# Start-up synchronisation of a scatter-add GNN kernel: which semaphore covers the accumulator's zero fill, and the index copies of the first turn

A Trainium2 kernel in raw Bass, reviewed for correctness before it was run.

## The reference

~~~python
import numpy as np
import jax
import jax.numpy as jnp
def _softmax(x, axis=-1):
    return jax.nn.softmax(x, axis=axis)
def _gelu(x):
    return jax.nn.gelu(x, approximate=True)
def _silu(x):
    return jax.nn.silu(x)
def _sigmoid(x):
    return jax.nn.sigmoid(x)
def _layernorm(x, axis=-1, eps=1e-05):
    m = jnp.mean(x, axis=axis, keepdims=True)
    v = jnp.var(x, axis=axis, keepdims=True)
    return (x - m) / jnp.sqrt(v + eps)
def _scatter_add(tgt, idx, src, axis=0):
    return tgt.at[idx].add(src)
def _segment_sum(src, seg, n):
    return jax.ops.segment_sum(src, seg, n)
kernel_name = 'mk_gnn_resnorm_d1_gnn_r8_4a25e2'
def setup_inputs(seed: int=0):
    np.random.seed(seed)
    _w = jnp.asarray
    def _rec_inputs():
        import jax
        import jax.numpy as jnp
        _gk = jax.random.key(seed)
        x = -0.0005121 + 1.001 * jax.random.normal(jax.random.fold_in(_gk, 1), (12500, 64), jnp.float32)
        src = jax.random.randint(jax.random.fold_in(_gk, 2), (400000,), 0, 12500, jnp.int32)
        dst = jnp.minimum((12500 * jax.random.uniform(jax.random.fold_in(_gk, 3), (400000,)) ** 2.0).astype(jnp.int32), 99999)
        _o = jnp.argsort(dst, stable=True)
        src = src[_o]
        dst = dst[_o]
        edge_attr_64 = -8.16379e-05 + 0.999858 * jax.random.normal(jax.random.fold_in(_gk, 12), (400000, 64), jnp.float32)
        return (x, src, dst, edge_attr_64)
    x, src, dst, edge_attr_64 = _rec_inputs()
    def _L0_gnn_setup():
        import jax, jax.numpy as jnp
        import numpy as np
        N_NODES = 6250
        N_EDGES = 200000
        HID = 64
        key = jax.random.key(seed)
        ks = jax.random.split(key, 8)
        node_feat = jax.random.normal(ks[0], (N_NODES, HID), dtype=jnp.float32)
        edge_feat = jax.random.normal(ks[1], (N_EDGES, HID), dtype=jnp.float32)
        src = jax.random.randint(ks[2], (N_EDGES,), 0, N_NODES, dtype=jnp.int32)
        dst = jax.random.randint(ks[3], (N_EDGES,), 0, N_NODES, dtype=jnp.int32)
        s1 = 1.0 / np.sqrt(HID)
        s2 = 1.0 / np.sqrt(2 * HID)
        W1 = jax.random.uniform(ks[4], (HID, 2 * HID), jnp.float32, -s1, s1)
        b1 = jax.random.uniform(ks[5], (2 * HID,), jnp.float32, -s1, s1)
        W2 = jax.random.uniform(ks[6], (2 * HID, HID), jnp.float32, -s2, s2)
        b2 = jax.random.uniform(ks[7], (HID,), jnp.float32, -s2, s2)
        return {'node_feat': node_feat, 'edge_feat': edge_feat, 'src': src, 'dst': dst, 'W1': W1, 'b1': b1, 'W2': W2, 'b2': b2}
    _L0_gnn_all = _L0_gnn_setup()
    _L0_gnn_in = {k: v for k, v in _L0_gnn_all.items() if k in ('W1', 'b1', 'W2', 'b2')}
    del _L0_gnn_all
    return {'x': x, 'src': src, 'dst': dst, 'edge_attr_64': edge_attr_64, 'L0_gnn_W1': _L0_gnn_in['W1'], 'L0_gnn_b1': _L0_gnn_in['b1'], 'L0_gnn_W2': _L0_gnn_in['W2'], 'L0_gnn_b2': _L0_gnn_in['b2']}
def reference(x, src, dst, edge_attr_64, L0_gnn_W1, L0_gnn_b1, L0_gnn_W2, L0_gnn_b2):
    import jax
    import jax.numpy as jnp
    def _L0_gnn_ref(node_feat, edge_feat, src, dst, W1, b1, W2, b2):
        import jax, jax.numpy as jnp
        import numpy as np
        N_NODES = 6250
        N_EDGES = 200000
        HID = 64
        msg = node_feat[src] + edge_feat
        agg = jax.ops.segment_sum(msg, dst, num_segments=node_feat.shape[0])
        h = jax.nn.relu(agg @ W1 + b1)
        return h @ W2 + b2
    x = _layernorm(x + _L0_gnn_ref(x, edge_attr_64, src, dst, L0_gnn_W1, L0_gnn_b1, L0_gnn_W2, L0_gnn_b2), axis=-1)
    return x
_drawn_inputs = setup_inputs
def setup_inputs(seed=0):
    import zlib
    import numpy as np
    out = dict(_drawn_inputs(seed))
    spreads = {}
    factors = {'L0_gnn_b1': 3.143}
    for name, (base, spread) in spreads.items():
        noise = np.random.default_rng([zlib.crc32(name.encode()), seed]).standard_normal(out[name].shape)
        drawn = base * np.exp(spread * noise) if base else spread * noise
        out[name] = jnp.asarray(drawn.astype(out[name].dtype))
    for name, factor in factors.items():
        out[name] = (out[name] * factor).astype(out[name].dtype)
    return out
~~~

## The kernel before

This version passed the check below.

~~~python
import numpy as np
from contextlib import ExitStack
import concourse.bass as bass
from concourse import mybir
P = 128
HALF_EPS = 1e-5
def build(nc, x, src, dst, edge_attr, w1, b1, w2, b2, out):
    f32, i32, bf16 = mybir.dt.float32, mybir.dt.int32, mybir.dt.bfloat16
    ALU, ACT, AX = mybir.AluOpType, mybir.ActivationFunctionType, mybir.AxisListType
    N, D = x.shape
    E = src.shape[0]
    HID = w1.shape[1]
    TILES = 5
    SLOTS = 5
    CHUNK = P * TILES
    NCH = E // CHUNK
    TURNS = NCH // SLOTS
    assert TILES == SLOTS and NCH * CHUNK == E and TURNS * SLOTS == NCH and TURNS <= P
    SHIFT = 6
    WIN = 1 << SHIFT
    NWIN = -(-N // WIN)
    NPAD = N + WIN
    NODE_P, NODE_I = 125, 4
    BLOCK = NODE_P * NODE_I
    NBLK = N // BLOCK
    BTURNS = NBLK // SLOTS
    assert NBLK * BLOCK == N and BTURNS * SLOTS == NBLK
    edge_v = edge_attr.rearrange("(c p j) f -> c p (j f)", p=P, j=TILES)
    src_v = src.rearrange("(t e) -> t e", t=TURNS)
    dst_v = dst.rearrange("(t e) -> t e", t=TURNS)
    x_v = x.rearrange("(b p i) f -> p b (i f)", p=NODE_P, i=NODE_I)
    out_v = out.rearrange("(b p i) f -> b p (i f)", p=NODE_P, i=NODE_I)
    row_dram = nc.dram_tensor("chunk_rows", (2, NCH), i32, kind="Internal").ap()
    with ExitStack() as ctx:
        def sb(name, shape, dt=f32):
            return ctx.enter_context(nc.sbuf_tensor(name, shape, dt))
        def sem(name):
            return ctx.enter_context(nc.semaphore(name))
        ident = sb("ident", [P, P])
        iota_row = sb("iota_row", [P, WIN])
        win_start = sb("win_start", [P, NWIN])
        dst_i = sb("dst_i", [TURNS, SLOTS * CHUNK], i32)
        src_i = sb("src_i", [TURNS, SLOTS * CHUNK], i32)
        src_f = sb("src_f", [TURNS, SLOTS * CHUNK])
        rel = sb("rel", [TURNS, SLOTS * CHUNK])
        least = sb("least", [TURNS, SLOTS])
        most = sb("most", [TURNS, SLOTS])
        span = sb("span", [TURNS, SLOTS])
        least_i = sb("least_i", [TURNS, SLOTS], i32)
        span_i = sb("span_i", [TURNS, SLOTS], i32)
        nwin_i = sb("nwin_i", [TURNS, SLOTS], i32)
        base_row = sb("base_row", [1, NCH], i32)
        nwin_row = sb("nwin_row", [1, NCH], i32)
        scan = [sb("scan0", [1, NCH]), sb("scan1", [1, NCH])]
        first_row = sb("first_row", [1, NCH + 1], i32)
        final_row = sb("final_row", [1, NCH], i32)
        rel_t = sb("rel_t", [P, NCH * TILES])
        idx_t = sb("idx_t", [P, NCH * TILES], i32)
        idx = [sb(f"idx{s}", [P, TILES], i32) for s in range(SLOTS)]
        msg = [sb(f"msg{s}", [P, TILES * D]) for s in range(SLOTS)]
        onehot = [sb(f"onehot{s}", [P, TILES * WIN]) for s in range(SLOTS)]
        agg = sb("agg", [D, NPAD])
        x_sb = sb("x_sb", [NODE_P, NBLK * NODE_I * D])
        w1_sb = sb("w1_sb", [D, HID])
        w2_sb = sb("w2_sb", [HID, D])
        b1_sb = sb("b1_sb", [HID, 1])
        b2_sb = sb("b2_sb", [1, D])
        ones = sb("ones", [1, NODE_P])
        eps = sb("eps", [NODE_P, 1])
        hid = [sb(f"hid{s}", [HID, BLOCK]) for s in range(2)]
        res = [sb(f"res{s}", [NODE_P, NODE_I, D]) for s in range(2)]
        cen = [sb(f"cen{s}", [NODE_P, NODE_I, D]) for s in range(2)]
        sq = [sb(f"sq{s}", [NODE_P, NODE_I, D]) for s in range(2)]
        tot = [sb(f"tot{s}", [NODE_P, NODE_I]) for s in range(2)]
        var = [sb(f"var{s}", [NODE_P, NODE_I]) for s in range(2)]
        std = [sb(f"std{s}", [NODE_P, NODE_I]) for s in range(2)]
        rstd = [sb(f"rstd{s}", [NODE_P, NODE_I]) for s in range(2)]
        outb = [sb(f"outb{s}", [NODE_P, NODE_I, D]) for s in range(2)]
        bank = [ctx.enter_context(nc.psum_tensor(f"bank{i}", [P, 512], f32)) for i in range(8)]
        iota_ps = bank[7][:, 0:WIN]
        win_ps = [bank[s][0:D, 0:WIN] for s in range(SLOTS)]
        src_ps = [bank[k][:, :].rearrange("p (k t) -> p k t", t=P) for k in (0, 1)]
        dst_ps = [bank[k][:, :].rearrange("p (k t) -> p k t", t=P) for k in (2, 3)]
        hid_ps = [bank[0][:, 0:BLOCK], bank[1][:, 0:BLOCK]]
        y_ps = [bank[2][0:NODE_P, 0:NODE_I * D], bank[3][0:NODE_P, 0:NODE_I * D]]
        consts_made = sem("consts_made")
        iota_ready = sem("iota_ready")
        dst_in = sem("dst_in")
        src_in = sem("src_in")
        dst_rel = sem("dst_rel")
        prep = sem("prep")
        rows_out = sem("rows_out")
        rows_in = sem("rows_in")
        rows_ready = sem("rows_ready")
        src_cast = sem("src_cast")
        src_turned = sem("src_turned")
        src_taken = sem("src_taken")
        dst_turned = sem("dst_turned")
        dst_taken = sem("dst_taken")
        scanned = sem("scanned")
        idx_ready = [sem(f"idx_ready{s}") for s in range(SLOTS)]
        edges_in = [sem(f"edges_in{s}") for s in range(SLOTS)]
        gathered = [sem(f"gathered{s}") for s in range(SLOTS)]
        onehot_ready = sem("onehot_ready")
        summed = sem("summed")
        added = sem("added")
        weights_in = sem("weights_in")
        x_in = sem("x_in")
        hid_summed = sem("hid_summed")
        hid_ready = sem("hid_ready")
        y_summed = sem("y_summed")
        res_ready = sem("res_ready")
        tot_ready = sem("tot_ready")
        cen_ready = sem("cen_ready")
        sq_ready = sem("sq_ready")
        rstd_ready = sem("rstd_ready")
        var_ready = sem("var_ready")
        std_ready = sem("std_ready")
        out_ready = sem("out_ready")
        stored = [sem("stored0"), sem("stored1")]
        block = ctx.enter_context(nc.Block())
        NTR = SLOTS * TILES
        GROUPS = [(k, min(4, NTR - k)) for k in range(0, NTR, 4)]
        @block.sync
        def _(sp):
            sp.dma_start(dst_i[:, :], dst_v).then_inc(dst_in, 16)
            sp.dma_start(src_i[:, :], src_v).then_inc(src_in, 16)
            sp.dma_start(w1_sb[:, :], w1).then_inc(weights_in, 16)
            sp.dma_start(w2_sb[:, :], w2).then_inc(weights_in, 16)
            sp.dma_start(b1_sb[:, :], b1.rearrange("(h o) -> h o", o=1)).then_inc(weights_in, 16)
            sp.dma_start(b2_sb[:, :], b2.rearrange("(o f) -> o f", o=1)).then_inc(weights_in, 16)
            sp.wait_ge(prep, 5)
            sp.dma_start(row_dram[0].rearrange("(t s) -> t s", s=SLOTS), least_i[:, :]).then_inc(rows_out, 16)
            sp.dma_start(row_dram[1].rearrange("(t s) -> t s", s=SLOTS), nwin_i[:, :]).then_inc(rows_out, 16)
            sp.wait_ge(rows_out, 32)
            sp.dma_start(base_row[:, :], row_dram[0:1, :]).then_inc(rows_in, 16)
            sp.dma_start(nwin_row[:, :], row_dram[1:2, :]).then_inc(rows_in, 16)
            for s in range(SLOTS):
                sp.dma_start(msg[s][:, :], edge_v[s]).then_inc(edges_in[s], 16)
            sp.dma_start(x_sb[:, :].rearrange("p (b k) -> p b k", b=NBLK), x_v).then_inc(x_in, 16)
            sp.wait_ge(rows_ready, 2)
            with sp.Fori(1, TURNS) as t:
                for s in range(SLOTS):
                    before = sp.value_load(first_row[0:1, bass.ds(t * SLOTS + (s - SLOTS + 1), 1)],
                                           min_val=0, max_val=NCH * NWIN)
                    sp.wait_ge(summed, before)
                    sp.dma_start(msg[s][:, :], edge_v[t * SLOTS + s]).then_inc(edges_in[s], 16)
            with sp.Fori(0, NBLK - 1, 2) as b:
                for k in range(2):
                    sp.wait_ge(out_ready, b + (k + 1))
                    sp.dma_start(out_v[b + k], outb[k][:, :, :].rearrange("p i f -> p (i f)")).then_inc(stored[k], 16)
            sp.wait_ge(out_ready, NBLK)
            sp.dma_start(out_v[NBLK - 1], outb[0][:, :, :].rearrange("p i f -> p (i f)")).then_inc(stored[0], 16)
            sp.wait_ge(stored[0], 16 * (NBLK // 2 + 1))
            sp.wait_ge(stored[1], 16 * (NBLK // 2))
        @block.gpsimd
        def _(pool):
            nc.gpsimd.memset(ident[:, :], 0.0).then_inc(consts_made, 1)
            nc.gpsimd.iota(iota_row[:, :], pattern=[[1, WIN]], base=0, channel_multiplier=0,
                           allow_small_or_imprecise_dtypes=True).then_inc(consts_made, 1)
            nc.gpsimd.iota(win_start[:, :], pattern=[[WIN, NWIN]], base=0, channel_multiplier=0,
                           allow_small_or_imprecise_dtypes=True).then_inc(consts_made, 1)
            nc.gpsimd.memset(ones[:, :], 1.0).then_inc(consts_made, 1)
            nc.gpsimd.memset(eps[:, :], HALF_EPS).then_inc(consts_made, 1)
            nc.gpsimd.memset(agg[:, :], 0.0).then_inc(consts_made, 1)
            pool.wait_ge(consts_made, 6)
            nc.gpsimd.affine_select(out=ident[:, :], in_=ident[:, :], compare_op=ALU.not_equal, fill=1.0, base=0,
                                    pattern=[[-1, P]], channel_multiplier=1).then_inc(consts_made, 1)
            with pool.Fori(16, 16 * TURNS + 1, 16) as due:
                for s in range(SLOTS):
                    pool.wait_ge(consts_made, 7)
                    pool.wait_ge(edges_in[s], due)
                    pool.wait_ge(idx_ready[s], due)
                    for j in range(TILES):
                        pool.indirect_dma_start(msg[s][:, j * D:(j + 1) * D], None, x,
                                                bass.IndirectOffsetOnAxis(ap=idx[s][:, j:j + 1], axis=0),
                                                compute_op=ALU.add).then_inc(gathered[s], 16)
        def tiles_of(flat):
            return flat[:, :].rearrange("t (s p j) -> t s j p", s=SLOTS, j=TILES)
        @block.scalar
        def _(act):
            act.wait_ge(src_in, 16)
            nc.scalar.copy(src_f[:, :], src_i[:, :]).then_inc(src_cast, 1)
            act.wait_ge(consts_made, 7)
            nc.scalar.copy(iota_ps, iota_row[:, :]).then_inc(iota_ready, 1)
            for g, (k, n) in enumerate(GROUPS):
                act.wait_ge(src_turned, g + 1)
                nc.scalar.copy(idx_t[:, :].rearrange("p (t k) -> p k t", k=NTR)[:, k:k + n, :],
                               src_ps[g % 2][:, 0:n, 0:TURNS]).then_inc(src_taken, 1)
            act.wait_ge(src_taken, len(GROUPS))
            with act.Fori(0, TURNS) as t:
                for s in range(SLOTS):
                    act.wait_ge(gathered[s], t * (16 * TILES))
                    nc.scalar.copy(idx[s][:, :],
                                   idx_t[:, bass.ds((t * SLOTS + s) * TILES, TILES)]).then_inc(idx_ready[s], 16)
            act.wait_ge(weights_in, 64)
            def relu(b, k, first=False):
                act.wait_ge(hid_summed, b + 1)
                if not first:
                    act.wait_ge(y_summed, b - 1)
                nc.scalar.activation(hid[k][:, :], hid_ps[k], ACT.Relu, bias=b1_sb[:, 0:1]).then_inc(hid_ready, 1)
            def root(b, k):
                act.wait_ge(var_ready, b + 1)
                nc.scalar.activation(std[k][:, :], var[k][:, :], ACT.Sqrt, bias=eps[:, 0:1],
                                     scale=1.0 / D).then_inc(std_ready, 1)
            relu(0, 0, True)
            relu(1, 1, True)
            with act.Fori(0, NBLK - 3, 2) as b:
                for k in range(2):
                    root(b + k, k)
                    relu(b + (k + 2), k)
            root(NBLK - 3, 0)
            relu(NBLK - 1, 0)
            root(NBLK - 2, 1)
            root(NBLK - 1, 0)
        @block.vector
        def _(dve):
            dve.wait_ge(dst_in, 16)
            chunks = dst_i[:, :].rearrange("t (s e) -> t s e", s=SLOTS)
            nc.vector.tensor_reduce(least[:, :], chunks, axis=AX.X, op=ALU.min).then_inc(prep, 1)
            nc.vector.tensor_reduce(most[:, :], chunks, axis=AX.X, op=ALU.max).then_inc(prep, 1)
            dve.wait_ge(prep, 2)
            nc.vector.tensor_copy(least_i[:, :], least[:, :]).then_inc(prep, 1)
            nc.vector.tensor_tensor(span_i[:, :], most[:, :], least[:, :], ALU.subtract).then_inc(prep, 1)
            dve.wait_ge(prep, 4)
            nc.vector.tensor_scalar(nwin_i[:, :], span_i[:, :], SHIFT, None, ALU.arith_shift_right).then_inc(prep, 1)
            nc.vector.tensor_tensor(rel[:, :].rearrange("t (s e) -> t s e", s=SLOTS), chunks,
                                    least[:, :].unsqueeze(2).broadcast_to([TURNS, SLOTS, CHUNK]),
                                    ALU.subtract).then_inc(dst_rel, 1)
            for g, (k, n) in enumerate(GROUPS):
                dve.wait_ge(dst_turned, g + 1)
                nc.vector.tensor_copy(rel_t[:, :].rearrange("p (t k) -> p k t", k=NTR)[:, k:k + n, :],
                                      dst_ps[g % 2][:, 0:n, 0:TURNS]).then_inc(dst_taken, 1)
            dve.wait_ge(rows_in, 32)
            nc.vector.tensor_scalar(scan[0][:, :], nwin_row[:, :], 1.0, None, ALU.add).then_inc(scanned, 1)
            steps, at = 1, 1
            while at < NCH:
                dve.wait_ge(scanned, steps)
                a, b = scan[(steps - 1) % 2], scan[steps % 2]
                nc.vector.tensor_copy(b[:, 0:at], a[:, 0:at])
                nc.vector.tensor_tensor(b[:, at:], a[:, at:], a[:, 0:NCH - at], ALU.add).then_inc(scanned, 1)
                steps, at = steps + 1, 2 * at
            dve.wait_ge(scanned, steps)
            nc.vector.memset(first_row[:, 0:1], 0)
            nc.vector.tensor_copy(first_row[:, 1:], scan[(steps - 1) % 2][:, :]).then_inc(rows_ready, 1)
            nc.vector.tensor_scalar(final_row[:, :], scan[(steps - 1) % 2][:, :], -1.0, None,
                                    ALU.add).then_inc(rows_ready, 1)
            dve.wait_ge(rows_ready, 2)
            dve.wait_ge(dst_taken, len(GROUPS))
            dve.wait_ge(iota_ready, 1)
            dve.wait_ge(consts_made, 7)
            def mark(c, s, w):
                return nc.vector.scalar_tensor_tensor(
                    out=onehot[s][:, :].rearrange("p (j n) -> p j n", j=TILES),
                    in0=iota_ps.unsqueeze(1).broadcast_to([P, TILES, WIN]), scalar=win_start[:, bass.ds(w, 1)],
                    in1=rel_t[:, bass.ds(c * TILES, TILES)].unsqueeze(2).broadcast_to([P, TILES, WIN]),
                    op0=ALU.add, op1=ALU.is_equal).then_inc(onehot_ready, 1)
            def add(s, base, w, v):
                dve.wait_ge(summed, v + 1)
                dve.wait_ge(added, v)
                at = agg[:, bass.ds((base + w * WIN).with_bounds(min_val=0, max_val=N - 1), WIN)]
                return nc.vector.tensor_tensor(at, at, win_ps[s], ALU.add).then_inc(added, 1)
            def chunk(t, s, pending):
                c = t * SLOTS + s
                first = dve.value_load(first_row[0:1, bass.ds(c, 1)], min_val=0, max_val=NCH * NWIN)
                final = dve.value_load(final_row[0:1, bass.ds(c, 1)], min_val=0, max_val=NCH * NWIN)
                base = dve.value_load(base_row[0:1, bass.ds(c, 1)], min_val=0, max_val=N - 1)
                mark(c, s, 0)
                if pending is not None:
                    add(*pending)
                with dve.If(first < final):
                    with dve.Fori(first, final) as v:
                        w = (v - first).with_bounds(min_val=0, max_val=NWIN - 2)
                        add(s, base, w, v)
                        mark(c, s, w + 1)
                return s, base, (final - first).with_bounds(min_val=0, max_val=NWIN - 1), final
            with dve.Fori(0, TURNS) as t:
                pending = None
                for s in range(SLOTS):
                    pending = chunk(t, s, pending)
                add(*pending)
            dve.wait_ge(x_in, 16)
            def residual(b, k):
                dve.wait_ge(y_summed, b + 1)
                xb = x_sb[:, bass.ds(b * (NODE_I * D), NODE_I * D)].rearrange("p (i f) -> p i f", i=NODE_I)
                nc.vector.tensor_tensor(res[k][:, :, :], y_ps[k].rearrange("p (i f) -> p i f", i=NODE_I), xb,
                                        ALU.add).then_inc(res_ready, 1)
                dve.wait_ge(res_ready, b + 1)
                nc.vector.tensor_reduce(tot[k][:, :], res[k][:, :, :], axis=AX.X, op=ALU.add).then_inc(tot_ready, 1)
                dve.wait_ge(tot_ready, b + 1)
                nc.vector.scalar_tensor_tensor(
                    out=cen[k][:, :, :], in0=tot[k][:, :].unsqueeze(2).broadcast_to([NODE_P, NODE_I, D]),
                    scalar=-1.0 / D, in1=res[k][:, :, :], op0=ALU.mult, op1=ALU.add).then_inc(cen_ready, 1)
                dve.wait_ge(cen_ready, b + 1)
                nc.vector.tensor_tensor(sq[k][:, :, :], cen[k][:, :, :], cen[k][:, :, :],
                                        ALU.mult).then_inc(sq_ready, 1)
                dve.wait_ge(sq_ready, b + 1)
                nc.vector.tensor_reduce(var[k][:, :], sq[k][:, :, :], axis=AX.X, op=ALU.add).then_inc(var_ready, 1)
            def scale(b, k, first=False):
                dve.wait_ge(std_ready, b + 1)
                nc.vector.reciprocal(rstd[k][:, :], std[k][:, :]).then_inc(rstd_ready, 1)
                dve.wait_ge(rstd_ready, b + 1)
                if not first:
                    dve.wait_ge(stored[k], (b - k) * 8)
                nc.vector.tensor_tensor(outb[k][:, :, :], cen[k][:, :, :],
                                        rstd[k][:, :].unsqueeze(2).broadcast_to([NODE_P, NODE_I, D]),
                                        ALU.mult).then_inc(out_ready, 1)
            residual(0, 0)
            residual(1, 1)
            scale(0, 0, True)
            residual(2, 0)
            scale(1, 1, True)
            residual(3, 1)
            with dve.Fori(2, NBLK - 3, 2) as b:
                for k in range(2):
                    scale(b + k, k)
                    residual(b + (k + 2), k)
            scale(NBLK - 3, 0)
            residual(NBLK - 1, 0)
            scale(NBLK - 2, 1)
            scale(NBLK - 1, 0)
        @block.tensor
        def _(pe):
            def turn(g, ps, flat, turned, taken):
                k, n = GROUPS[g]
                if g >= 2:
                    pe.wait_ge(taken, g - 1)
                for i in range(n):
                    s, j = divmod(k + i, TILES)
                    tr = nc.tensor.transpose(ps[g % 2][:, i, 0:TURNS], tiles_of(flat)[:, s, j, :],
                                             ident[0:TURNS, 0:TURNS])
                tr.then_inc(turned, 1)
            pe.wait_ge(src_cast, 1)
            pe.wait_ge(consts_made, 7)
            for g in range(len(GROUPS)):
                turn(g, src_ps, src_f, src_turned, src_taken)
                pe.wait_ge(dst_rel, 1)
                turn(g, dst_ps, rel, dst_turned, dst_taken)
            pe.wait_ge(src_taken, len(GROUPS))
            pe.wait_ge(dst_taken, len(GROUPS))
            pe.wait_ge(rows_ready, 2)
            with pe.Fori(16 * TILES, 16 * TILES * TURNS + 1, 16 * TILES) as due:
                for s in range(SLOTS):
                    c = (due // 16) + (s - TILES)
                    first = pe.value_load(first_row[0:1, bass.ds(c, 1)], min_val=0, max_val=NCH * NWIN)
                    after = pe.value_load(first_row[0:1, bass.ds(c + 1, 1)], min_val=1, max_val=NCH * NWIN)
                    pe.wait_ge(rows_ready, 2)
                    pe.wait_ge(gathered[s], due)
                    with pe.Fori(first, after) as v:
                        pe.wait_ge(onehot_ready, v + 1)
                        for j in range(TILES):
                            mm = nc.tensor.matmul(win_ps[s], msg[s][:, j * D:(j + 1) * D],
                                                  onehot[s][:, j * WIN:(j + 1) * WIN],
                                                  start=(j == 0), stop=(j == TILES - 1))
                        mm.then_inc(summed, 1)
            pe.wait_ge(weights_in, 64)
            total = pe.value_load(first_row[0:1, NCH:NCH + 1], min_val=0, max_val=NCH * NWIN)
            pe.wait_ge(added, total)
            def hidden(b, k, first=False):
                if not first:
                    pe.wait_ge(hid_ready, b - 1)
                nc.tensor.matmul(hid_ps[k], w1_sb[:, :], agg[:, bass.ds(b * BLOCK, BLOCK)],
                                 start=True, stop=True).then_inc(hid_summed, 1)
            def project(b, k, first=False):
                pe.wait_ge(hid_ready, b + 1)
                if not first:
                    pe.wait_ge(res_ready, b - 1)
                for i in range(NODE_I):
                    y = y_ps[k][:, i * D:(i + 1) * D]
                    nc.tensor.matmul(y, hid[k][:, i::NODE_I], w2_sb[:, :], start=True, stop=False)
                    mm = nc.tensor.matmul(y, ones[:, :], b2_sb[:, :], start=False, stop=True)
                mm.then_inc(y_summed, 1)
            hidden(0, 0, True)
            hidden(1, 1, True)
            project(0, 0, True)
            hidden(2, 0)
            project(1, 1, True)
            hidden(3, 1)
            with pe.Fori(2, NBLK - 3, 2) as b:
                for k in range(2):
                    project(b + k, k)
                    hidden(b + (k + 2), k)
            project(NBLK - 3, 0)
            hidden(NBLK - 1, 0)
            project(NBLK - 2, 1)
            project(NBLK - 1, 0)
INPUTS = ["x", "src", "dst", "edge_attr_64", "L0_gnn_W1", "L0_gnn_b1", "L0_gnn_W2", "L0_gnn_b2"]
def kernel(**inputs):
    import concourse.bacc as bacc
    from concourse.bass_utils import run_bass_kernel_spmd
    nc = bacc.Bacc("TRN2", target_bir_lowering=False, num_devices=1)
    arrays, args = {}, []
    for name in INPUTS:
        a = np.ascontiguousarray(inputs[name])
        arrays[f"in_{name}"] = a
        args.append(nc.dram_tensor(f"in_{name}", a.shape, mybir.dt.from_np(a.dtype), kind="ExternalInput").ap())
    shape = inputs["x"].shape
    args.append(nc.dram_tensor("out_nodes", shape, mybir.dt.float32, kind="ExternalOutput").ap())
    build(nc, *args)
    r = run_bass_kernel_spmd(nc, [arrays], core_ids=[0])
    return r.results[0]["out_nodes"]
~~~

## The change

The zero fill of `agg` now signals `added`, the semaphore that already serialises the accumulations into `agg`, so `consts_made` no longer counts the largest memset. `consts_made` then counts five constants plus the identity's `affine_select`, and every wait on `added` moves up by one. On the Scalar engine the first turn of index copies is peeled out of the loop, because it has no earlier gather to wait for.

~~~diff
--- before.py
+++ after.py
@@ -161,15 +161,15 @@
             nc.gpsimd.iota(win_start[:, :], pattern=[[WIN, NWIN]], base=0, channel_multiplier=0,
                            allow_small_or_imprecise_dtypes=True).then_inc(consts_made, 1)
             nc.gpsimd.memset(ones[:, :], 1.0).then_inc(consts_made, 1)
             nc.gpsimd.memset(eps[:, :], HALF_EPS).then_inc(consts_made, 1)
-            nc.gpsimd.memset(agg[:, :], 0.0).then_inc(consts_made, 1)
-            pool.wait_ge(consts_made, 6)
+            nc.gpsimd.memset(agg[:, :], 0.0).then_inc(added, 1)
+            pool.wait_ge(consts_made, 5)
             nc.gpsimd.affine_select(out=ident[:, :], in_=ident[:, :], compare_op=ALU.not_equal, fill=1.0, base=0,
                                     pattern=[[-1, P]], channel_multiplier=1).then_inc(consts_made, 1)
             with pool.Fori(16, 16 * TURNS + 1, 16) as due:
                 for s in range(SLOTS):
-                    pool.wait_ge(consts_made, 7)
+                    pool.wait_ge(consts_made, 6)
                     pool.wait_ge(edges_in[s], due)
                     pool.wait_ge(idx_ready[s], due)
                     for j in range(TILES):
                         pool.indirect_dma_start(msg[s][:, j * D:(j + 1) * D], None, x,
@@ -180,16 +180,18 @@
         @block.scalar
         def _(act):
             act.wait_ge(src_in, 16)
             nc.scalar.copy(src_f[:, :], src_i[:, :]).then_inc(src_cast, 1)
-            act.wait_ge(consts_made, 7)
+            act.wait_ge(consts_made, 6)
             nc.scalar.copy(iota_ps, iota_row[:, :]).then_inc(iota_ready, 1)
             for g, (k, n) in enumerate(GROUPS):
                 act.wait_ge(src_turned, g + 1)
                 nc.scalar.copy(idx_t[:, :].rearrange("p (t k) -> p k t", k=NTR)[:, k:k + n, :],
                                src_ps[g % 2][:, 0:n, 0:TURNS]).then_inc(src_taken, 1)
             act.wait_ge(src_taken, len(GROUPS))
-            with act.Fori(0, TURNS) as t:
+            for s in range(SLOTS):
+                nc.scalar.copy(idx[s][:, :], idx_t[:, s * TILES:(s + 1) * TILES]).then_inc(idx_ready[s], 16)
+            with act.Fori(1, TURNS) as t:
                 for s in range(SLOTS):
                     act.wait_ge(gathered[s], t * (16 * TILES))
                     nc.scalar.copy(idx[s][:, :],
                                    idx_t[:, bass.ds((t * SLOTS + s) * TILES, TILES)]).then_inc(idx_ready[s], 16)
@@ -247,18 +249,18 @@
                                     ALU.add).then_inc(rows_ready, 1)
             dve.wait_ge(rows_ready, 2)
             dve.wait_ge(dst_taken, len(GROUPS))
             dve.wait_ge(iota_ready, 1)
-            dve.wait_ge(consts_made, 7)
+            dve.wait_ge(consts_made, 6)
             def mark(c, s, w):
                 return nc.vector.scalar_tensor_tensor(
                     out=onehot[s][:, :].rearrange("p (j n) -> p j n", j=TILES),
                     in0=iota_ps.unsqueeze(1).broadcast_to([P, TILES, WIN]), scalar=win_start[:, bass.ds(w, 1)],
                     in1=rel_t[:, bass.ds(c * TILES, TILES)].unsqueeze(2).broadcast_to([P, TILES, WIN]),
                     op0=ALU.add, op1=ALU.is_equal).then_inc(onehot_ready, 1)
             def add(s, base, w, v):
                 dve.wait_ge(summed, v + 1)
-                dve.wait_ge(added, v)
+                dve.wait_ge(added, v + 1)
                 at = agg[:, bass.ds((base + w * WIN).with_bounds(min_val=0, max_val=N - 1), WIN)]
                 return nc.vector.tensor_tensor(at, at, win_ps[s], ALU.add).then_inc(added, 1)
             def chunk(t, s, pending):
                 c = t * SLOTS + s
@@ -330,9 +332,9 @@
                     tr = nc.tensor.transpose(ps[g % 2][:, i, 0:TURNS], tiles_of(flat)[:, s, j, :],
                                              ident[0:TURNS, 0:TURNS])
                 tr.then_inc(turned, 1)
             pe.wait_ge(src_cast, 1)
-            pe.wait_ge(consts_made, 7)
+            pe.wait_ge(consts_made, 6)
             for g in range(len(GROUPS)):
                 turn(g, src_ps, src_f, src_turned, src_taken)
                 pe.wait_ge(dst_rel, 1)
                 turn(g, dst_ps, rel, dst_turned, dst_taken)
@@ -354,9 +356,9 @@
                                                   start=(j == 0), stop=(j == TILES - 1))
                         mm.then_inc(summed, 1)
             pe.wait_ge(weights_in, 64)
             total = pe.value_load(first_row[0:1, NCH:NCH + 1], min_val=0, max_val=NCH * NWIN)
-            pe.wait_ge(added, total)
+            pe.wait_ge(added, total + 1)
             def hidden(b, k, first=False):
                 if not first:
                     pe.wait_ge(hid_ready, b - 1)
                 nc.tensor.matmul(hid_ps[k], w1_sb[:, :], agg[:, bass.ds(b * BLOCK, BLOCK)],
~~~

## The check

The check is the build for the chip, then a run in the instruction-level simulator with its race detector on. The run must end, and the outputs must be finite and agree with the reference within bounds. The ways it can end:

A. it passes
B. a data race: two accesses to the same memory (SBUF, PSUM or DRAM) that nothing orders, a PSUM bank conflict among them
C. a semaphore race: a wait that different increments can meet, or an increment or clear that is not ordered with a wait and can change what the wait sees
D. deadlock or hang: instructions wait on each other for ever, whether the build finds the cycle, the simulator stops, or the run times out
E. NaN or inf turns up in an output or on the way
F. wrong values: finite, but they differ from the reference by more than the check allows
G. a read of memory that was never written or still holds another tile's data, or an access out of bounds
H. the build refuses the kernel: no space, an operand or instruction that the hardware rules do not allow, or a check of the builder such as low-precision accumulation
I. the chip stops the program with an error

## The review, before the run

**`consts_made`.** Pool now raises it for `ident`, `iota_row`, `win_start`, `ones` and `eps`, which makes 5. It then waits for 5, and `affine_select` makes 6. The sixth increment is issued only after that wait, so 5 needs all five fills. All four later waits (Pool loop, ACT, DVE, PE) were lowered from 7 to 6. A leftover 7 would hang, and none remains. A wait for 6 still covers `ident` and `ones` for PE, `iota_row` and `eps` for ACT, and `win_start` for DVE. Safe.

**`agg`, the place that deserves the least trust.** The writers are the Pool memset and the DVE `add`, which also reads it; the other reader is PE in `hidden`. The old order of memset before add came from `dve.wait_ge(consts_made, 7)`; that wait is now for 6, and the memset no longer raises `consts_made`. The replacement is `dve.wait_ge(added, v + 1)`.
- At v = 0 the wait is for 1. No DVE add has been issued yet, so only the memset can supply that 1. The first add is therefore ordered behind the fill.
- At v = k the wait is for k + 1, with the memset and adds 0..k-1 as the only increments issued. All of them are needed, so no subset can satisfy it.
- The fill covers all of `[D, NPAD]`, and a window starts at N-1 at most, so it ends inside NPAD. No read of unwritten bytes.

`added` now has two raising engines, which is the shape where a semaphore race could hide. Here every DVE increment follows, in DVE's own stream, a wait that already needs the Pool increment. No two increments compete.

**PE's final wait.** A chunk makes `final - first + 1` = nwin + 1 adds. `first_row[NCH]` is the inclusive scan of nwin + 1, so there are `total` adds plus one memset. `pe.wait_ge(added, total + 1)` is met exactly when everything has landed. Leaving it at `total` would have let PE read before the last add; it was changed.

**Pipeline within DVE.** Add v still waits for add v-1, now at count v + 1. Overlapping windows of neighbouring chunks remain serialised. `summed` is untouched, and so is the SP reload guard that uses it.

**Pool order.** The `agg` memset may be in flight while `affine_select` is queued, but the two touch different tensors. The gathers write `msg` and read `idx`, never `agg`. Taking the fill out of the count that the Pool loop waits for exposes nothing.

**Index copies.**
- The peeled copies write `idx[s]` from `idx_t[:, s*5 : s*5+5]`, which equals the old t = 0 slice.
- They follow `act.wait_ge(src_taken, len(GROUPS))`, so `idx_t` is complete.
- Each raises `idx_ready[s]` by 16. The loop over t = 1..124 brings it to 16·125 = 2000.
- Pool waits for 16, 32, ..., 2000, so the counts match.
- At t = 1 the copy waits for `gathered[s]` ≥ 80, which is five DMAs of 16. Turn 0 has then finished reading `idx[s]`.
- The last slice starts at (124·5+4)·5 = 3120 and ends at 3125 = NCH·TILES. In bounds.

**Deadlock.** The memset waits for nothing. DVE can reach its first add without PE needing `added` early. The first gathers need edges, indices and `consts_made` 6, and each has a source outside the cycle.

**Build.** `v + 1` was already used for `summed`, and `total + 1` is the same kind of register expression. There is no new buffer, dtype or bank use.

**Numerics, PSUM and tail.** The matmul groups, bank reuse after `src_taken`/`dst_taken`, the layer norm and the stores are unchanged from a version that passed.

The remaining doubt is only whether the detector dislikes one semaphore raised by two engines even when the raises are ordered.

A 93%, B 1.5%, C 2.5%, D 1%, E 0.3%, F 0.7%, G 0.4%, H 0.5%, I 0.1%

Forecast: A.

## The result

The version passed the check.

## Which parts matter

Each of these was run through the same check:

- the change without its part at lines 165 to 166 (from `nc.gpsimd.memset(agg[:, :], 0.0).then_inc(consts_made, 1)`) of the kernel before: failed with a data race ("RaceCondition: Single-core race (core 0) / READ(ident) without proper synchronization with prior op WRITE(ident) which is Pool instruction #12, but this READ is only synchronized with Pool instructions through #11. / Prior Instruction I-227 :  PL TensorScalarAffineSelect out=[dt.float32@ident_set:[[128, 128], [1, 128]]] in=[R[Pool_val_1065353216_228], dt.float32@ident_set:[[128, 128], [1, 128]]] base=0 pattern=[[-1, 128]] channel_multiplier=1 compare_op=AluOpType.not_equal fill_value=nan  update:S[consts_made]++1")
- the change without its part at lines 184 to 191 (from `act.wait_ge(consts_made, 7)`) of the kernel before: deadlocked ("DeadlockException: Deadlock detected! / simulate(): machine quiescent with 33 timeline(s) still parked — deadlock: /   core 0 I-1134: parked on DeviceAcquire { device: Engine { engine: PE, component: WAIT_STAGE }, role: OTHER, parts: DeviceParts { mask: 65535, mode: 0 } }")
- the change without its part at lines 334 to 358 (from `pe.wait_ge(consts_made, 7)`) of the kernel before: deadlocked ("DeadlockException: Deadlock detected! / simulate(): machine quiescent with 59 timeline(s) still parked — deadlock: /   core 0 I-1120: parked on DeviceAcquire { device: Engine { engine: PE, component: WAIT_STAGE }, role: OTHER, parts: DeviceParts { mask: 65535, mode: 0 } }")

## Why

The risk in this change is counting. One increment moved from `consts_made` to `added`, so every wait on either semaphore had to move with it.

**`consts_made` and `ident`.** Pool raises it five times and waits with `pool.wait_ge(consts_made, 5)`. Only then does it issue the `affine_select` that makes the count 6. A wait for 6 elsewhere therefore means that `ident` is complete.

The run without the part at lines 165 to 166 shows how thin that is. There the `agg` memset supplies the sixth increment and `affine_select` the seventh, while the consumers wait for 6. The detector reported "READ(ident) without proper synchronization with prior op WRITE(ident)" and named the `TensorScalarAffineSelect` as the prior instruction. Apart from `affine_select` itself, only the PE transposes read `ident`. That variant also leaves `added` without Pool's increment, so by count the first add could never start. The race was what the check reported.

**A wait left at 7.** Two runs show this end of the slip.
- Scalar's wait: Pool's last increment is the sixth, so Scalar stands at `act.wait_ge(consts_made, 7)` for ever. The copies that raise `src_taken` come after it in Scalar's code. PE, at its third group, reaches `pe.wait_ge(taken, g - 1)` and waits there for Scalar. The tool text shows an instruction parked on acquiring PE's wait stage but names no semaphore; the place is read from the code.
- PE's wait: PE itself stops at 7, before its first transpose. Scalar and Vector, further on in their own code, then wait for `src_turned` and `dst_turned`, which PE never raises.

By the same count, a 7 left in Pool's loop or on Vector would also hang (not run).

**`agg`.** Vector's own wait for the zero fill was `dve.wait_ge(consts_made, 7)`. It is now `dve.wait_ge(added, v + 1)`. At v = 0 only the memset can supply the 1. At v = k the only increments that can have been issued are the memset and adds 0 to k-1, exactly k + 1, so all are needed. No smaller set can meet the wait, although two engines raise the semaphore. Had the wait stayed at `v`, the first add would have waited for 0 and nothing in that wait would have held it behind the fill (not run). `affine_select` still stands after the memset in Pool's code, so whether the waits for 6 would have kept the order is not settled.

**PE's last wait.** `first_row[0:1, NCH:NCH + 1]` holds the total number of adds. With the memset that makes `total + 1`, so the wait covers every add. The run without lines 334 to 358 restored the 7 as well and deadlocked on it, so it says nothing about a leftover `total`. By count that value lets PE past one add early. The last add falls on the highest nodes and PE's first blocks read the lowest, so whether the check would have failed is not settled.

**Index copies.** Five peeled copies raise each `idx_ready[s]` to 16, and turns 1 to 124 bring it to 2000, which Pool's last wait needs. At t = 0 the old loop waited for `gathered[s]` ≥ 0, so the peel drops a wait that was always met. The run without this part restored Scalar's 7 too, so the peel was never tested alone.

Whether the change saves time is not shown.

## On a chip

No run on a chip is shown, so a pass leaves real timing and the hoped-for earlier start open. The hand-over of `agg` rests on the memset's own `.then_inc(added, 1)`: the Trainium skill's GPSIMD page says that an instruction completes only when all eight cores are done, so the count should cover the whole fill there too.

## The review in hindsight

The forecast was right. Two steps decided it. The first was counting `consts_made` as five fills and then a gated sixth, with all four later waits lowered. The second was the case split on `added`: at v = 0 only the memset can supply the 1, and at v = k every issued increment is needed. The one doubt the review kept, whether the detector accepts two engines raising one semaphore in order, was settled for this kernel by the pass.

The statement that a leftover 7 "would hang" was borne out for Scalar and PE.

One sentence goes further than was worked out: "Leaving it at `total` would have let PE read before the last add". The count supports PE passing one add early. The review did not check whether the columns PE reads then overlap the window of the last add, and no run isolates it.

## What to carry to other kernels

When an increment moves from one semaphore to another, recount every wait on both. Here a wait left too high deadlocked, and an increment left on the old semaphore let a wait be met by count without the identity's last write. When a semaphore is raised by two engines, check that at each wait every increment that can have been issued is needed, or is ordered behind those that are. A run that leaves out a part holding two edits may test no more than one of them.
